# A change to a kernel

A Trainium2 kernel in raw Bass. Each change is traced through the code before it is run; then its result is given, and at the end why.

## The inputs

From the reference program:

~~~python
kernel_name = 'mk_macaron_d2_jaxref_r8_3f34ee'
~~~

The reference program's inputs, by name, type and shape:

~~~text
L0_attn_X: float32 [8, 256, 128]
L0_attn_Wq: float32 [128, 1024]
L0_attn_Wk: float32 [128, 256]
L0_attn_Wv: float32 [128, 256]
L0_attn_Wo: float32 [1024, 128]
L0_ffn_Wg: float32 [128, 8]
L0_ffn_bg: float32 [8]
L0_ffn_W0: float32 [8, 128, 512]
L0_ffn_b0: float32 [8, 512]
L0_ffn_W1: float32 [8, 128, 512]
L0_ffn_b1: float32 [8, 512]
L0_ffn_W2: float32 [8, 512, 128]
L0_ffn_b2: float32 [8, 128]
L1_attn_w: float32 [128]
L1_attn_u: float32 [128]
L1_attn_rk: float32 [128]
L1_attn_rv: float32 [128]
L1_attn_rr: float32 [128]
L1_attn_crk: float32 [128]
L1_attn_crr: float32 [128]
L1_attn_Wk: float32 [128, 128]
L1_attn_Wv: float32 [128, 128]
L1_attn_Wr: float32 [128, 128]
L1_attn_Wck: float32 [512, 128]
L1_attn_Wcv: float32 [128, 512]
L1_attn_Wcr: float32 [128, 128]
L1_attn_ln1_g: float32 [128]
L1_attn_ln1_b: float32 [128]
L1_attn_ln2_g: float32 [128]
L1_attn_ln2_b: float32 [128]
L1_ffn_W1: float32 [8, 128, 512]
L1_ffn_b1: float32 [8, 512]
L1_ffn_W2: float32 [8, 512, 128]
L1_ffn_b2: float32 [8, 128]
L1_ffn_gate_W: float32 [128, 8]
L1_ffn_shared_W: float32 [128, 128]
L1_ffn_shared_b: float32 [128]
L1_ffn_gamma: float32 [128]
L1_ffn_beta: float32 [128]
~~~

## The kernel

This version passes the check below. Parts that the changes do not touch are left out, as marked.

~~~python
import concourse.bass as bass
from concourse import mybir
from contextlib import ExitStack
F32 = mybir.dt.float32
R32 = mybir.dt.float32r
U32 = mybir.dt.uint32
I32 = mybir.dt.int32
ALU = mybir.AluOpType
ACT = mybir.ActivationFunctionType
AX = mybir.AxisListType
P = 128
B, T, D = 8, 256, 128
NT = B * T // P
NBLK = 4
TPB = NT // NBLK
BC = TPB * P
E = 8
HC = 4
EPS = 1e-5
TS = P
NTILE = (2 * NT * P + E * (TS - 1)) // TS
NA = -(-NTILE // 2) * 2
SLOTS_BASE = 2 * NT * P
WSLOTS, XSLOTS, PIECES, LAG = 5, 6, 4, 3
PLACES, PLAG, OUT, HIDS = 7, 7, 4, 12
GLU_COLS = 3 * 512 + 2 * HC + 1
# ... lines 27 to 44 left out
class Moe:
    def __init__(self, name, gated):
        self.name, self.gated = name, gated
        self.ups = 2 if gated else 1
        self.cols = GLU_COLS if gated else MLP_COLS
        self.places = WSLOTS if gated else PLACES
# ... lines 51 to 54 left out
        self.combine_scale = 0.5 if gated else 1.0
        self.func = ACT.Silu if gated else ACT.Gelu
def turns_of(slots, i):
    return len(range(i, NTILE, slots))
def signals_of_one_use(kind, what):
    if kind in ("glu", "mlp"):
        per = {"_up": HC * NTILE, "_act": HC * NTILE, "_hid": HC * NTILE, "_dn": HC * NTILE, "_gT": NTILE, "_xt": NTILE,
               "_ysb": NTILE, "_yT": NTILE, "_yo": NTILE, "_xn_out": 16 * NBLK, "_logits": 1, "_scattered": 16 * NTILE, "_incl": 1, "_offs": 1,
               "_te": 1, "_pos": 1, "_onehot": PIECES, "_table": 1, "_idx": 1, "_gap": 1, "_tanh": 1}
        places = WSLOTS if kind == "glu" else PLACES
        for i in range(places):
            per[f"_w_in{i}"] = 16 * turns_of(places, i)
        for i in range(XSLOTS):
# ... lines 68 to 77 stand in the diff
    def __init__(self, kind, use, moe_use):
        self.kind, self.use, self.moe_use = kind, use, moe_use
    def shared(self, what):
        return self.kind in ("glu", "mlp") and what not in OF_ONE_KIND
    def __add__(self, what):
        return ("moe" if self.shared(what) else self.kind) + what
    def at(self, what, value):
        return value + (self.moe_use if self.shared(what) else self.use) * signals_of_one_use(self.kind, what)
def later(value):
    return not isinstance(value, int) or value > 0
def build_program(nc, x_in, glu_pack, glu_gate, glu_gate_b, mlp_pack, mlp_gate, mlp_shared, mlp_rows,
                  attn_pack, rwkv_pack, rwkv_cols, out, stages=("glu", "attn", "glu", "mlp", "rwkv", "mlp")):
    ctx = ExitStack()
    with ctx:
# ... lines 92 to 94 left out
        def sem(name):
            if name not in sems:
                sems[name] = ctx.enter_context(nc.semaphore(name))
            return sems[name]
        x_tok = sb("x_tok", [P, NT, D])
        ident = sb("ident", [P, P])
# ... lines 101 to 105 left out
        rstd = sb("rstd", [P, SLOTS, TPB])
        scale_in = sb("scale_in", [P, NBLK, TPB])
        shift_in = sb("shift_in", [P, NBLK, TPB])
# ... lines 109 to 117 left out
        banks = [ctx.enter_context(nc.psum_tensor(f"bank{i}", [P, 512], F32)) for i in range(8)]
# ... lines 119 to 136 left out
        gate_raw = {"glu": sb("glu_gate_raw", [P, E]), "mlp": sb("mlp_gate_raw", [P, E])}
# ... lines 138 to 140 left out
        half_gamma = sb("half_gamma", [P, D])
# ... lines 142 to 148 left out
        rank = sb("rank", [P, E, NT])
        place = sb("place", [P, 2, E, NT])
# ... lines 151 to 156 left out
        pos = sb("pos", [P, 2, NT])
        pos_i = sb("pos_i", [P, 2 * NT], I32)
        pos_a = sb("pos_a", [P, 2 * NT], I32)
        pos_b = sb("pos_b", [P, 2 * NT], I32)
        sidx = sb("sidx", [P, NA], U32)
        gidx = sb("gidx", [P, NA], U32)
        gap = sb("gap", [P, NT])
        tanh_gap = sb("tanh_gap", [P, NT])
        w_tok = sb("w_tok", [P, 2, NT])
# ... lines 166 to 169 left out
        al = sb("attn_lo", [P, OCOL], R32)
        row_at = sb("row_at", [P, 2])
        key_at = sb("key_at", [P, KEYS])
        seen = sb("seen", [P, 3, KEYS])
# ... lines 174 to 185 stand in the diff
            ("kd", [P, 2, 2, XAW], F32), ("vd", [P, 2, TPB, 2, 2, HD], F32),
            ("q_sb", [P, 2, 2 * QB, 2, 4, QW], F32), ("k_sb", [P, 2, 2 * QB, 2, 2, KEYS], F32),
# ... lines 188 to 193 stand in the diff
        def overlapped(x):
            first = x[:, :, 0:WK]
            return bass.AP(first.tensor, first.offset, [list(first.ap[0]), list(first.ap[1]), [QW, QB], [1, WK]])
        (xa, xb_f, xin, kf, vf, rf, mm, t1, t2, ss, aa, qf, zf, relu, kc, sig, outs) = shared_place(
            ("xa", [P, 2, 2, T + 1], F32), ("xb", [P, 2, 2, T + 1], F32), ("xin", [P, NT, D], F32),
            ("kf", [P, B, T], F32), ("vf", [P, B, T], F32), ("rf", [P, B, T], F32), ("mm", [P, B, T + 1], F32),
            ("t1", [P, B, T], F32), ("t2", [P, B, T], F32), ("ss", [P, B, T + 1], F32), ("aa", [P, B, T + 1], F32),
            ("qf", [P, B, T], F32), ("zf", [P, B, T], F32), ("relu", [P, 2, BC], F32), ("kc", [P, 4, BC], F32), ("sig", [P, 2, BC], F32),
            ("outs", [P, 2, BC], F32))
        order = [(Stage(kind, stages[:n].count(kind), sum(k in ("glu", "mlp") for k in stages[:n])), kind)
                 for n, kind in enumerate(stages)]
        def prepared(n):
            return n > 0 and order[n][1] == "rwkv" and order[n - 1][1] == "mlp"
        def feeds(n):
            return n + 1 < len(order) and prepared(n + 1)
        def x_done(n):
            return sem("x_loaded") if n < 0 else sem(order[n][0] + "_x_done")
        def x_at(n, blocks):
            return 16 * NBLK if n < 0 else order[n][0].at("_x_done", blocks)
        chain = [0]
        def link(ins):
            chain[0] += 1
            ins.then_inc(sem("dve_chain"), 1)
            nc.vector.wait_ge(sem("dve_chain"), chain[0])
        block = ctx.enter_context(nc.Block())
        def rstd_pool(pool, st, name, n, slot=0):
            pool.wait_ge(sem(st + name + "_var"), st.at(name + "_var", n + 1))
            pool.tensor_tensor(rstd[:, slot, :], var_eps[:, slot, :], neghalf[:, :], ALU.pow).then_inc(
# ... lines 222 to 226 left out
        def moments(v, st, name, src, slot=0):
            for t in range(TPB):
                ins = nc.vector.bn_stats(stats[:, slot, t, :], src(t))
            link(ins)
            for t in range(TPB):
                ins = nc.vector.bn_aggr(meanvar[:, slot, t, :], stats[:, slot, t, :])
            link(ins)
            nc.vector.tensor_scalar_add(var_eps[:, slot, :], meanvar[:, slot, :, 1], EPS).then_inc(
                sem(st + name + "_var"), 1)
        def normalise(v, st, name, src, n, slot=0, dst=None):
# ... lines 237 to 242 left out
        def layernorm(v, st, name, src, n, dst=None):
# ... lines 244 to 257 left out
        def zero_values(sp):
            sp.wait_ge(sem("zero_rows_set"), 1)
            runs = 2 * NBLK * 2
            for first, count in ((0, LEFT), (LEFT + T, XAW - LEFT - T)):
                sp.dma_start(bass.AP(v_rows, first * 256, [[XAW * 256, runs], [256, count], [1, 256]]),
                             zero_rows[0:runs, :].unsqueeze(1).broadcast_to([runs, count, 256])).then_inc(
                    sem("v_zero"), 16)
        def moe_sp(sp, n, st, m):
            for b in range(NBLK):
                sp.wait_ge(sem(st + "_in_norm"), st.at("_in_norm", b + 1))
                sp.dma_start(xn_dram.ap().rearrange("(p t) d -> p t d", p=P)[:, TPB * b:TPB * (b + 1), :],
                             xm_tok[:, TPB * b:TPB * (b + 1), :]).then_inc(sem(st + "_xn_out"), 16)
# ... lines 270 to 279 left out
            sp.wait_ge(sem(st + "_scattered"), st.at("_scattered", 16 * NTILE))
# ... lines 281 to 285 left out
            for b in range(NBLK):
                src = y_dram.ap()[0:2 * NT * P, :].rearrange("(k p t) d -> p k t d", k=2, p=P)[:, :, TPB * b:TPB * (b + 1), :]
                for k in range(2):
                    sp.dma_start(y_in[:, k, TPB * b:TPB * (b + 1), :], src[:, k, :, :]).then_inc(
                        sem(st + f"_y_in{k}{b}"), 16)
# ... lines 291 to 298 left out
        def scatter(pool, n, st, m, j):
            pool.wait_ge(sem(st + "_yo"), st.at("_yo", j + 1))
            pool.indirect_dma_start(
                out=y_dram.ap()[0:2 * NT * P, :], out_offset=bass.IndirectOffsetOnAxis(ap=sidx[:, j:j + 1], axis=0),
                in_=yo[:, j, :], in_offset=None, bounds_check=SLOTS_BASE - 1, oob_is_err=False).then_inc(
                sem(st + "_scattered"), 16)
# ... lines 305 to 314 left out
        def moe_pool(pool, n, st, m):
# ... lines 316 to 318 left out
                    sem(st + "_in_rstd"), 1)
            pool.wait_ge(sem(st + "_xn_out"), st.at("_xn_out", 16 * NBLK))
            pool.wait_ge(sem(st + "_idx"), st.at("_idx", 1))
            for j in range(NTILE):
# ... lines 323 to 390 stand in the diff
                                               rstd[:, OUT_SLOT + b, :], ALU.mult, ALU.mult).then_inc(
# ... lines 392 to 398 stand in the diff
        def moe_act(act, n, st, m):
            def enter(b):
                act.wait_ge(sem(st + "_xT"), st.at("_xT", b + 1))
                act.activation(xT_sb[:, b, :], TRS[b % 2][:, :], ACT.Copy).then_inc(sem(st + "_xT_sb"), 1)
            def norm(b):
                act.wait_ge(sem(st + "_in_shift"), st.at("_in_shift", b + 1))
                for t in range(TPB):
                    ins = act.activation(xm_tok[:, TPB * b + t, :], x_tok[:, TPB * b + t, :], ACT.Identity,
                                         bias=shift_in[:, b, t:t + 1], scale=scale_in[:, b, t:t + 1])
# ... lines 408 to 414 left out
            act.activation(tanh_gap[:, :], gap[:, :], ACT.Tanh, scale=0.5).then_inc(sem(st + "_tanh"), 1)
            if not m.gated:
                for b in range(NBLK):
                    act.wait_ge(sem(st + "_shared"), st.at("_shared", b + 1))
                    act.activation(sh_tok[:, TPB * b:TPB * (b + 1), :],
                                   banks[b][:, :].rearrange("p (t d) -> p t d", d=D), ACT.Gelu).then_inc(
                        sem(st + "_shared_act"), 1)
            (gated_tiles_act if m.gated else plain_tiles_act)(act, n, st, m)
            tail_act(act, n, st, m)
        def gated_tiles_act(act, n, st, m):
            def tile_in(j):
# ... lines 426 to 428 left out
                act.activation(xt[:, j % 2, :], XT, ACT.Copy).then_inc(sem(st + "_xt"), 1)
            def chunk(j, c):
# ... lines 431 to 434 left out
                act.activation(act_ring[:, k % 4, :], banks[k % 4][:, 0:TS], m.func,
                               bias=weight(m, j, m.bias_act + c, 1)).then_inc(sem(st + "_act"), 1)
            def tile_out(j):
# ... lines 438 to 440 left out
                act.activation(yt[:, j % 2, :], YD[j % 2], ACT.Identity,
                               bias=weight(m, j, m.bias_out, 1)).then_inc(sem(st + "_ysb"), 1)
# ... lines 443 to 453 left out
        def plain_tiles_act(act, n, st, m):
            def tile_in(j):
# ... lines 456 to 458 left out
                act.activation(xt[:, j % 4, :], turned_in(j), ACT.Copy).then_inc(sem(st + "_xt"), 1)
            def chunk(j, c):
# ... lines 461 to 464 left out
                act.activation(hid[:, k % HIDS, :], banks[j % 3][:, c * TS:(c + 1) * TS], m.func,
                               bias=weight(m, j, m.bias_act + c, 1)).then_inc(sem(st + "_hid"), 1)
            def tile_out(j):
# ... lines 468 to 470 left out
                act.activation(yt[:, j % 3, :], YD[j % 2], ACT.Identity,
                               bias=weight(m, j, m.bias_out, 1)).then_inc(sem(st + "_ysb"), 1)
# ... lines 473 to 482 left out
        def moe_pe(pe, n, st, m):
            g = "glu" if m.gated else "mlp"
            def enter(b):
# ... lines 486 to 488 left out
                for t in range(TPB):
                    ins = nc.tensor.transpose(TRS[b % 2][:, t * P:(t + 1) * P], xm_tok[:, TPB * b + t, :], ident[:, :])
                ins.then_inc(sem(st + "_xT"), 1)
            def gates(b):
                pe.wait_ge(sem(st + "_xT_sb"), st.at("_xT_sb", b + 1))
                for t in range(TPB):
                    at = (TPB * b + t) * E
# ... lines 496 to 502 stand in the diff
            else:
                pe.wait_ge(sem("first_gate_in"), 32)
            def warm(times):
                for _ in range(times):
                    nc.tensor.matmul(banks[4][:, 0:P], ident[:, :], ident[:, :], start=True, stop=True)
# ... lines 508 to 515 left out
            def shared(b):
                nc.tensor.matmul(banks[b][:, :], ones_sq[0:1, :], shared_row[0:1, :], start=True, stop=False)
                for t in range(TPB):
                    ins = nc.tensor.matmul(banks[b][:, t * P:(t + 1) * P], xT_sb[:, b, t * P:(t + 1) * P],
                                           shared_raw[:, 0:D], start=False, stop=t == TPB - 1)
                ins.then_inc(sem(st + "_shared"), 1)
            if not m.gated:
                shared(0)
            pe.wait_ge(sem(st + "_incl"), st.at("_incl", 1))
            nc.tensor.matmul(OFFS, tri[:, :], incl[:, :, NT - 1], start=True, stop=True)
            nc.tensor.matmul(TOTS, ones_sq[:, :], incl[:, :, NT - 1], start=True, stop=True).then_inc(
                sem(st + "_offs"), 1)
            if not m.gated:
                shared(1)
                shared(2)
            for i in range(PIECES):
                pe.wait_ge(sem(st + "_onehot"), st.at("_onehot", i + 1))
                for q in range(2 * NT // PIECES):
                    u = 2 * NT // PIECES * i + q
                    ins = nc.tensor.matmul(TABLE, oh_b[:, u, :], oh_a[:, u, :], start=u == 0, stop=u == 2 * NT - 1)
            ins.then_inc(sem(st + "_table"), 1)
# ... lines 537 to 542 stand in the diff
                pe.wait_ge(sem(st + f"_xg_in{slot}"), st.at(f"_xg_in{slot}", 16 * (j // XSLOTS + 1)))
                if j:
                    pe.wait_ge(sem(st + "_xt"), st.at("_xt", j))
                nc.tensor.transpose(XT, xg[:, j, :], ident[:, :]).then_inc(sem(st + "_gT"), 1)
            def up(j, c):
# ... lines 548 to 553 left out
                nc.tensor.matmul(banks[k % 4][:, TS:2 * TS], weight(m, j, c * P, P), xt[:, j % 2, :],
                                 start=True, stop=True)
                nc.tensor.matmul(banks[k % 4][:, 0:TS], weight(m, j, 512 + c * P, P), xt[:, j % 2, :],
                                 start=True, stop=True).then_inc(sem(st + "_up"), 1)
            def down(k):
# ... lines 559 to 562 left out
                nc.tensor.matmul(YD[j % 2], weight(m, j, 1024 + c * P, P), hid[:, k % 4, :],
                                 start=c == 0, stop=c == HC - 1).then_inc(sem(st + "_dn"), 1)
            def tile_out(j):
                pe.wait_ge(sem(st + "_ysb"), st.at("_ysb", j + 1))
                if j:
                    pe.wait_ge(sem(st + "_yo"), st.at("_yo", j))
                nc.tensor.transpose(YO, yt[:, j % 2, :], ident[:, :]).then_inc(sem(st + "_yT"), 1)
# ... lines 570 to 584 left out
        def plain_tiles_pe(pe, n, st, m):
            def tile_in(j):
                slot = j % XSLOTS
                pe.wait_ge(sem(st + f"_xg_in{slot}"), st.at(f"_xg_in{slot}", 16 * (j // XSLOTS + 1)))
                if j == 2:
                    pe.wait_ge(sem(st + "_shared_act"), st.at("_shared_act", NBLK))
                if j - 3 >= OUT:
                    pe.wait_ge(sem(st + "_yo"), st.at("_yo", j - 2 - OUT))
                elif j >= 3:
                    pe.wait_ge(sem(st + "_xt"), st.at("_xt", j - 2))
                nc.tensor.transpose(turned_in(j), xg[:, j, :], ident[:, :]).then_inc(sem(st + "_gT"), 1)
            def up(j, c):
                slot = j % m.places
                if c == 0:
# ... lines 599 to 602 left out
                    else:
                        pe.wait_ge(sem(st + "_shared_act"), st.at("_shared_act", j + 1))
# ... lines 605 to 613 left out
            def tile_out(j):
                pe.wait_ge(sem(st + "_ysb"), st.at("_ysb", j + 1))
                if j + OUT >= NTILE:
                    pe.wait_ge(sem(st + "_yo"), st.at("_yo", j - 2))
                nc.tensor.transpose(turned_out(j), yt[:, j % 3, :], ident[:, :]).then_inc(sem(st + "_yT"), 1)
# ... lines 619 to 638 left out
        def masks(v):
# ... lines 640 to 642 left out
            for r in range(1, 4):
                link(nc.vector.tensor_scalar(row_at[:, 1:2], row_at[:, 0:1], float(QW), float(-QW),
                                             ALU.is_ge, ALU.mult))
                link(nc.vector.tensor_tensor(row_at[:, 0:1], row_at[:, 0:1], row_at[:, 1:2], ALU.add))
# ... lines 647 to 649 left out
            link(nc.vector.tensor_tensor(seen[:, 2, :], seen[:, 0, :], seen[:, 1, :], ALU.mult))
            for q in range(2):
                link(nc.vector.tensor_scalar(seen[:, q, :], key_at[:, :], float(SINK + LEFT - QW * q), None, ALU.is_ge))
                link(nc.vector.tensor_tensor(seen[:, q, :], seen[:, q, :], seen[:, 2, :], ALU.mult))
# ... lines 654 to 656 left out
            nc.vector.tensor_scalar(mask[:, :, :], seen[:, :, :], -1.0, -HIDDEN, ALU.add, ALU.mult).then_inc(
                sem("mask_ready"), 1)
        def constants(v):
            v.wait_ge(sem("small_in"), 16 * 9)
            nc.vector.tensor_scalar(one_minus[:, :], mix_cols[:, C_RK:C_RK + 5], -1.0, 1.0, ALU.mult, ALU.add)
            nc.vector.tensor_scalar_mul(half_u[:, :], mix_cols[:, C_U:C_U + 1], 0.5)
            nc.vector.tensor_scalar_mul(half_gamma[:, :], half_gamma[:, :], 0.5)
            nc.vector.tensor_scalar_mul(half_beta[:, :], half_beta[:, :], 0.5).then_inc(sem("const_ready"), 1)
            v.wait_ge(sem("const_ready"), 1)
        def moe_dve(v, n, st, m):
# ... lines 667 to 672 stand in the diff
                v.wait_ge(sem(st + "_in_rstd"), st.at("_in_rstd", b + 1))
                nc.vector.scalar_tensor_tensor(shift_in[:, b, :], meanvar[:, b % 2, :, 0], -1.0, scale_in[:, b, :],
                                               ALU.mult, ALU.mult).then_inc(sem(st + "_in_shift"), 1)
            enter_moments(0)
# ... lines 677 to 680 left out
            wide, flip = [P, E, NT], "p e t -> p t e"
            def by_token(x):
                return x.unsqueeze(1).broadcast_to(wide)
            weights8 = w8[:, :].unsqueeze(2).broadcast_to(wide)
# ... lines 685 to 687 left out
            lg = banks[5][:, 0:NT * E].rearrange("p (t e) -> p e t", e=E)
            if m.gated:
                link(nc.vector.tensor_tensor(logits[:, :, :], lg, gate_bias[:, :].unsqueeze(2).broadcast_to(wide),
                                             ALU.add))
# ... lines 692 to 732 left out
            per = 2 * NT // PIECES
            for i in range(PIECES):
# ... lines 735 to 740 left out
                nc.vector.tensor_tensor(oh_a[:, us, :], eq_a[:, us, :], code[:, us].unsqueeze(2).broadcast_to(hi),
                                        ALU.mult).then_inc(sem(st + "_onehot"), 1)
            v.wait_ge(sem(st + "_table"), st.at("_table", 1))
            link(nc.vector.tensor_scalar(sidx[:, :], TABLE, -1.0, float(SLOTS_BASE), ALU.mult, ALU.add))
            nc.vector.tensor_scalar(gidx[:, :], sidx[:, :], NT * P - 1, None, ALU.bitwise_and).then_inc(sem(st + "_idx"), 1)
# ... lines 746 to 749 left out
            if not m.gated:
                for b in range(NBLK):
                    tb = slice(TPB * b, TPB * (b + 1))
                    v.wait_ge(sem(st + "_shared_act"), st.at("_shared_act", b + 1))
# ... lines 754 to 758 left out
            def chunk(j, c):
                k = HC * j + c
                v.wait_ge(sem(st + "_act"), st.at("_act", k + 1))
                if k >= 4:
                    v.wait_ge(sem(st + "_dn"), st.at("_dn", k - 3))
                nc.vector.scalar_tensor_tensor(
                    hid[:, k % 4, :], banks[k % 4][:, TS:2 * TS], weight(m, j, m.bias_lin + c, 1),
                    act_ring[:, k % 4, :], ALU.add, ALU.mult).then_inc(sem(st + "_hid"), 1)
            def tile_out(j):
                v.wait_ge(sem(st + "_yT"), st.at("_yT", j + 1))
                nc.vector.tensor_copy(yo[:, j, :], YO if m.gated else turned_out(j)).then_inc(sem(st + "_yo"), 1)
            late = 2 if m.gated else OUT
            for j in range(NTILE):
                if m.gated:
# ... lines 773 to 776 left out
                if m.gated:
                    chunk(j, 2)
                    chunk(j, 3)
                if n == 0 and 8 <= j < 8 + 2 * OCOL // 512:
                    attn_weight(j - 8)
                if feeds(n) and 8 <= j < 8 + 11:
# ... lines 783 to 793 stand in the diff
            out_moments(1)
            out_shift(0)
            out_moments(2)
            out_shift(1)
            out_add(0)
            out_moments(3)
            out_shift(2)
            out_add(1)
            out_shift(3)
            out_add(2)
            out_add(3)
# ... lines 805 to 841 left out
        def attn_pool(pool, n, st, m):
            if n:
                pool.wait_ge(x_done(n - 1), x_at(n - 1, NBLK))
# ... lines 845 to 851 left out
            def normal(u):
                pool.wait_ge(sem(st + "_rowinv"), st.at("_rowinv", u + 1))
                pr = probs[0:ROWS, u % 4, :, :]
                pool.tensor_tensor(pr, pr, rowinv[0:ROWS, u % 4, :].unsqueeze(2).broadcast_to([ROWS, 8, KEYS]),
                                   ALU.mult).then_inc(sem(st + "_probs"), 1)
# ... lines 857 to 864 left out
        def attn_act(act, n, st, m):
            def enter(i):
# ... lines 867 to 869 left out
                act.activation(xa_h[:, :], banks[7][:, :], ACT.Copy).then_inc(sem(st + "_xh"), 1)
# ... lines 871 to 897 left out
            def turned(u):
# ... lines 899 to 901 left out
                act.activation(probsT[:, u % 2, :], banks[2 + u % 2][:, 0:4 * ROWS], ACT.Copy).then_inc(
                    sem(st + "_probsT_read"), 1)
            def mixed(u):
                i, q = u // QB, u % QB
                act.wait_ge(sem(st + "_y"), st.at("_y", u + 1))
                if q == 0 and i:
                    act.wait_ge(sem(st + "_wo_T"), st.at("_wo_T", i))
                act.activation(y_sb[:, :, :, q * QW:(q + 1) * QW].rearrange("p s j w -> p (s j) w"),
                               banks[4][:, 0:4 * ROWS].rearrange("p (g w) -> p g w", w=QW), ACT.Copy).then_inc(
                    sem(st + "_y_read"), 1)
            def leave(i):
                act.wait_ge(sem(st + "_wo_T"), st.at("_wo_T", i + 1))
                act.activation(wo_T[:, :], banks[7][:, :], ACT.Copy).then_inc(sem(st + "_wo_T_read"), 1)
# ... lines 915 to 941 left out
        def attn_pe(pe, n, st, m):
            def enter(i):
# ... lines 944 to 946 left out
                if i >= 3:
                    pe.wait_ge(x_done(n), x_at(n, i - 2))
# ... lines 949 to 997 left out
            def mix(u):
                i, q = u // QB, u % QB
                if q % VG == 0:
                    per = 128 if q == 0 else 64
                    pe.wait_ge(sem(st + f"_v_in{i % 2}{q // VG}"), per * (i // 2 + 1))
# ... lines 1003 to 1011 left out
            def leave(i):
                pe.wait_ge(sem(st + "_y_read"), st.at("_y_read", QB * (i + 1)))
                pe.wait_ge(sem(st + "_xl"), st.at("_xl", min(i + 3, NBLK)))
                if i:
                    pe.wait_ge(x_done(n), x_at(n, i))
# ... lines 1017 to 1024 left out
            if n:
                pe.wait_ge(x_done(n - 1), x_at(n - 1, NBLK))
# ... lines 1027 to 1048 left out
            mix(PAIRS - 3)
            turn(PAIRS - 1)
            mix(PAIRS - 2)
            mix(PAIRS - 1)
# ... lines 1053 to 1062 stand in the diff
                v.wait_ge(sem(st + "_xh"), st.at("_xh", i + 1))
                nc.vector.tensor_tensor(xa_l[:, :], banks[7][:, :], xa_h[:, :].bitcast(F32), ALU.subtract).then_inc(
                    sem(st + "_xl"), 1)
            def project(i, item):
                number = NI * i + ITEMS.index(item)
# ... lines 1068 to 1074 left out
            def key_windows(i, p2):
# ... lines 1076 to 1078 left out
                for h in range(2):
# ... lines 1080 to 1082 left out
                    nc.vector.tensor_copy(own[:, :, :, 0:SINK],
                                          dense[:, :, LEFT:LEFT + SINK].unsqueeze(2).broadcast_to([HD, 2, QB, SINK]))
# ... lines 1085 to 1105 left out
            def leave(i):
                v.wait_ge(sem(st + "_wo"), st.at("_wo", i + 1))
                xb = x_tok[:, TPB * i:TPB * (i + 1), :]
                nc.vector.tensor_tensor(xb, xb, banks[7][:, :].rearrange("p (t d) -> p t d", d=D),
                                        ALU.add).then_inc(x_done(n), 1)
# ... lines 1111 to 1142 left out
        def rwkv_weight(i):
            nc.vector.wait_ge(sem("rwkv_in"), 16)
            if i < 10:
                side, j = divmod(i, 5)
                lo, hi = ((KW, VW), (VW, RW), (RW, CKW), (CKW, CRW), (CRW, CVW))[j]
                scale = mix_cols[:, C_RK + j:C_RK + j + 1] if side == 0 else one_minus[:, j:j + 1]
# ... lines 1149 to 1152 left out
        def rwkv_sp(sp, n, st, m):
            if not prepared(n):
                if n:
                    sp.wait_ge(x_done(n - 1), x_at(n - 1, NBLK))
# ... lines 1157 to 1161 left out
        def rwkv_pool(pool, n, st, m):
            if n and not prepared(n):
                pool.wait_ge(x_done(n - 1), x_at(n - 1, NBLK))
            def first_powers(b):
                pool.wait_ge(sem(st + "_in_var"), st.at("_in_var", b + 1))
                pool.tensor_tensor(rstd2[:, b, :, :], var2[:, b, :, :],
                                   neghalf[:, :].unsqueeze(1).broadcast_to([P, 2, TPB]), ALU.pow).then_inc(
                    sem(st + "_in_rstd"), 1)
            def residual(b):
                pool.wait_ge(sem(st + "_in_rstd"), st.at("_in_rstd", b + 1))
                for t in range(TPB):
                    ins = pool.tensor_scalar(xin[:, TPB * b + t, :], x_tok[:, TPB * b + t, :],
                                             meanvar[:, IN_SLOT + b, t, 0:1], rstd2[:, b, 0, t:t + 1], ALU.subtract, ALU.mult)
                ins.then_inc(sem(st + "_xin"), 1)
            def sum_and_difference(b):
                pool.wait_ge(sem(st + "_aa"), st.at("_aa", b + 1))
                pool.tensor_tensor(zf[:, seqs(b), :], vf[:, seqs(b), :], aa[:, seqs(b), 0:T], ALU.subtract)
                pool.tensor_tensor(vf[:, seqs(b), :], vf[:, seqs(b), :], aa[:, seqs(b), 0:T], ALU.add).then_inc(
                    sem(st + "_va"), 1)
            def second_power(b):
                rstd_pool(pool, st, "_ln2", b, 2)
            def outer_residual(b):
                pool.wait_ge(sem(st + "_x1"), st.at("_x1", b + 1))
# ... lines 1185 to 1205 stand in the diff
                for b in range(1, NBLK):
                    residual(b)
            else:
                residual(0)
# ... lines 1210 to 1216 left out
        def rwkv_act(act, n, st, m):
            def enter(b):
# ... lines 1219 to 1221 left out
                act.activation(xa[:, b % 2, :, 1:T + 1], two(banks[6][:, :]), ACT.Identity, scale=mix_cols[:, C_G1:C_G1 + 1],
                               bias=mix_cols[:, C_B1:C_B1 + 1]).then_inc(sem(st + "_xa"), 1)
            def take(b, j):
                dst, scale = ((kf, 1.0), (vf, 0.25), (rf, 1.0))[j]
                act.wait_ge(sem(st + "_kvr"), st.at("_kvr", 3 * b + j + 1))
                act.activation(dst[:, seqs(b), :], two(banks[j][:, :]), ACT.Copy, scale=scale).then_inc(
# ... lines 1228 to 1235 left out
            def shares(b):
                act.wait_ge(sem(st + "_clip"), st.at("_clip", CLIPS.index((b, 1)) + 1))
                act.activation(qf[:, seqs(b), :], kf[:, seqs(b), :], ACT.Tanh, scale=0.5, bias=half_u[:, :]).then_inc(
                    sem(st + "_q"), 1)
            def gate(b):
                act.wait_ge(sem(st + "_kvr_read"), st.at("_kvr_read", 3 * b + 3))
                act.activation(rf[:, seqs(b), :], rf[:, seqs(b), :], ACT.Tanh, scale=0.5).then_inc(sem(st + "_gate"), 1)
            def second(b):
# ... lines 1244 to 1246 left out
                act.activation(xb_f[:, b % 2, :, 1:T + 1], two(banks[6][:, :]), ACT.Identity,
                               scale=mix_cols[:, C_G2:C_G2 + 1], bias=mix_cols[:, C_B2:C_B2 + 1]).then_inc(
# ... lines 1249 to 1257 left out
            def out_gate(b):
                act.wait_ge(sem(st + "_cr"), st.at("_cr", b + 1))
                if b >= 2:
                    act.wait_ge(sem(st + "_out"), st.at("_out", b - 1))
                act.activation(sig[:, b % 2, :], banks[2][:, :], ACT.Tanh, scale=0.5).then_inc(sem(st + "_sig"), 1)
# ... lines 1263 to 1322 left out
        def rwkv_pe(pe, n, st, m):
# ... lines 1324 to 1373 left out
            def down(b, c):
                k = HC * b + c
                pe.wait_ge(sem(st + "_kc"), st.at("_kc", k + 1))
                if c == 0 and b:
                    pe.wait_ge(sem(st + "_out"), st.at("_out", b))
# ... lines 1379 to 1383 left out
            if n and not prepared(n):
                pe.wait_ge(x_done(n - 1), x_at(n - 1, NBLK))
# ... lines 1386 to 1420 left out
        def rwkv_dve(v, n, st, m):
            w_cols = mix_cols[:, C_W:C_W + 1].broadcast_to([P, T])
            def stats_in(b):
                v.wait_ge(x_done(n - 1), x_at(n - 1, b + 1))
# ... lines 1425 to 1431 left out
                nc.vector.tensor_scalar(var2[:, b, 1, :], meanvar[:, IN_SLOT + b, :, 1], 1.0 + EPS, EPS * EPS, ALU.mult,
                                        ALU.add).then_inc(sem(st + "_in_var"), 1)
# ... lines 1434 to 1471 left out
            def gated(b):
# ... lines 1473 to 1478 left out
                nc.vector.scalar_tensor_tensor(z, rf[:, seqs(b), :], 1.0, z, ALU.add, ALU.mult).then_inc(sem(st + "_z"), 1)
            def first_sum(b):
# ... lines 1481 to 1483 left out
                nc.vector.tensor_tensor(x1, x1, banks[7][:, :].rearrange("p (t d) -> p t d", d=D), ALU.add).then_inc(
# ... lines 1485 to 1492 left out
            def leave(b):
                v.wait_ge(sem(st + "_cv"), st.at("_cv", HC * (b + 1)))
                v.wait_ge(sem(st + "_sig"), st.at("_sig", b + 1))
                nc.vector.scalar_tensor_tensor(outs[:, b % 2, :], sig[:, b % 2, :], 1.0, banks[5][:, :], ALU.add,
                                               ALU.mult).then_inc(sem(st + "_out"), 1)
                v.wait_ge(sem(st + "_out"), st.at("_out", b + 1))
                v.wait_ge(sem(st + "_x_x1"), st.at("_x_x1", b + 1))
                xb = x_tok[:, TPB * b:TPB * (b + 1), :]
                nc.vector.tensor_tensor(xb, xb, outs[:, b % 2, :].rearrange("p (t d) -> p t d", d=D), ALU.add).then_inc(
# ... lines 1502 to 1505 left out
            if prepared(n):
                out_moments, out_shift, out_add = plain_tail_dve(v, n - 1, order[n - 1][0], MLP)
# ... lines 1508 to 1568 left out
        GLU, MLP = Moe("glu", True), Moe("mlp", False)
# ... lines 1570 to 1574 left out
        def _(sp):
# ... lines 1576 to 1579 left out
            sp.dma_start(gate_raw["glu"][:, :], glu_gate).then_inc(sem("first_gate_in"), 16)
            sp.dma_start(gate_bias[:, :], glu_gate_b.broadcast_to([P, E])).then_inc(sem("first_gate_in"), 16)
            sp.dma_start(gate_raw["mlp"][:, :], mlp_gate).then_inc(sem("small_in"), 16)
            sp.dma_start(shared_raw[:, :], mlp_shared).then_inc(sem("small_in"), 16)
            sp.dma_start(half_gamma[:, :], mlp_rows[0:1, :].broadcast_to([P, D])).then_inc(sem("small_in"), 16)
            sp.dma_start(half_beta[:, :], mlp_rows[1:2, :].broadcast_to([P, D])).then_inc(sem("small_in"), 16)
# ... lines 1586 to 1590 left out
            for b in range(NBLK):
                sp.wait_ge(x_done(len(order) - 1), x_at(len(order) - 1, b + 1))
                sp.dma_start(out.rearrange("b (t p) d -> p (b t) d", p=P)[:, TPB * b:TPB * (b + 1), :],
                             x_tok[:, TPB * b:TPB * (b + 1), :]).then_inc(sem("stored"), 16)
            sp.wait_ge(sem("stored"), 16 * NBLK)
        @block.gpsimd
        def _(pool):
            pool.memset(ident[:, :], 0.0).then_inc(sem("ident_zero"), 1)
# ... lines 1599 to 1625 left out
        def _(act):
# ... lines 1627 to 1629 left out
        def _(pe):
# ... lines 1631 to 1634 left out
        def _(v):
# ... lines 1636 to 1640 left out
def _layout(i):
# ... lines 1642 to 1646 left out
    def pack(ups, down, biases):
        per = []
# ... lines 1649 to 1651 left out
        return np.ascontiguousarray(np.concatenate(per, axis=1))
    glu = pack([a("L0_ffn_W0"), a("L0_ffn_W1")], a("L0_ffn_W2"), [a("L0_ffn_b0"), a("L0_ffn_b1"), a("L0_ffn_b2")])
# ... lines 1654 to 1679 left out
~~~

## The check

Each version is built for the chip and then run in the instruction-level simulator with its race detector on. The run must end, and the outputs must be finite and agree with the reference within bounds. A version can fail by a data race, a semaphore race, a deadlock, NaN or inf, wrong values, a read of memory that it has not written, or a refusal by the build. The simulator fills memory that was never written with NaN and refuses most reads of bytes that still belong to an earlier tile.

## Change 1, to the kernel above

~~~diff
--- before.py
+++ after.py
@@ -68,10 +68,9 @@
             per[f"_xg_in{i}"] = 16 * turns_of(XSLOTS, i)
         for b in range(NBLK):
             per[f"_y_in0{b}"] = per[f"_y_in1{b}"] = 16
-        per["_y_first"] = per["_y_sum"] = NBLK - 1
         return per.get(what, NBLK)
     return NBLK
-OF_ONE_KIND = ("_act", "_shared", "_shared_act", "_out_var", "_out_rstd", "_out_shift", "_out_norm", "_out_gamma") + tuple(
+OF_ONE_KIND = ("_act", "_shared", "_shared_act", "_out_var", "_out_rstd", "_out_shift", "_out_norm") + tuple(
     f"_w_in{i}" for i in range(PLACES))
 OUT_SLOT, IN_SLOT, SLOTS = 3, 3 + NBLK, 3 + 2 * NBLK
 class Stage:
@@ -174,12 +173,12 @@
         def shared_place(*tensors):
             with ExitStack() as place:
                 return [place.enter_context(nc.sbuf_tensor(n, s, d)) for n, s, d in tensors]
-        xm_tok, xT_sb, wt, eq_a, oh_a, oh_b, xg, xt, act_ring, hid, yt, yo, y_in, sh_tok, mix_w, cv_w = shared_place(
-            ("xm_tok", [P, NT, D], F32), ("xT_sb", [P, NBLK, BC], F32), ("weights", [P, WSLOTS, GLU_COLS], F32),
+        wt, eq_a, oh_a, oh_b, xg, xt, act_ring, hid, yt, yo, diag, y_in, sh_tok, mix_w, cv_w = shared_place(
+            ("weights", [P, WSLOTS, GLU_COLS], F32),
             ("eq_a", [P, 2 * NT, NA], F32), ("oh_a", [P, 2 * NT, NA], R32), ("oh_b", [P, 2 * NT, P], R32),
             ("xg", [P, NTILE, D], F32), ("xt", [P, 4, TS], F32), ("act_ring", [P, 4, TS], F32),
             ("hid", [P, HIDS, TS], F32), ("yt", [P, 3, TS], F32), ("yo", [P, NTILE, D], F32),
-            ("y_in", [P, 2, NT, D], F32), ("sh_tok", [P, NT, D], F32),
+            ("diag", [P, 2, NT, P], F32), ("y_in", [P, 2, NT, D], F32), ("sh_tok", [P, NT, D], F32),
             ("mix_w", [P, 2, 1024], F32), ("cv_w", [P, 512], F32))
         xa_h, xa_l, kd, vd, q_sb, k_sb, v_sb, y_sb, scores, probs, probsT, rowmax, rowsum, rowinv, wo_T = shared_place(
             ("xa_hi", [P, BC], R32), ("xa_lo", [P, BC], R32),
@@ -188,6 +187,8 @@
             ("v_sb", [P, 2, 2, QB, 2, P], F32), ("y_sb", [P, 2, 8, QPAD], F32),
             ("scores", [P, 2, 8, KEYS], F32), ("probs", [P, 4, 8, KEYS], F32), ("probsT", [P, 2, 4 * ROWS], F32),
             ("rowmax", [P, 2, 8], F32), ("rowsum", [P, 2, 8], F32), ("rowinv", [P, 4, 8], F32), ("wo_T", [P, BC], F32))
+        xm_tok = diag[:, 0, :, :]
+        xT_sb = diag[:, 1, :, :].rearrange("p (b t) d -> p b (t d)", b=NBLK)
         zero_rows = y_in[:, 1, 0:2, :].rearrange("p t d -> p (t d)")
         attn_raw = y_in[:, 0, :, :].rearrange("p t d -> p (t d)")[:, 0:OCOL]
         rwkv_in = y_in[:, 0, :, :].rearrange("p t d -> p (t d)")[:, 0:RWKV_COLS]
@@ -323,68 +324,63 @@
                 gather(pool, n, st, m, j)
             for j in range(NTILE):
                 scatter(pool, n, st, m, j)
-            sums_pool(pool, n, st, m)
             if not m.gated and not feeds(n):
-                power, gamma = plain_tail_pool(pool, n, st)
-                power(0)
-                power(1)
-                gamma(0)
-                power(2)
-                gamma(1)
-                power(3)
-                gamma(2)
-                gamma(3)
+                power = plain_tail_pool(pool, n, st)
+                for b in range(NBLK):
+                    power(b)
         def tail_block(b):
             return slice(TPB * b, TPB * (b + 1))
-        def sums_pool(pool, n, st, m):
-            onto = x_tok if m.gated else sh_tok
-            for b in range(1, NBLK):
-                tb = tail_block(b)
-                pool.wait_ge(sem(st + "_y_first"), st.at("_y_first", b))
-                pool.tensor_tensor(onto[:, tb, :], onto[:, tb, :], y_in[:, 0, tb, :], ALU.add).then_inc(
-                    sem(st + "_y_sum"), 1)
         def plain_tail_pool(pool, n, st):
             def power(b):
                 rstd_pool(pool, st, "_out", b, OUT_SLOT + b)
-            def gamma(b):
-                tb = tail_block(b)
-                pool.wait_ge(sem(st + "_out_norm"), st.at("_out_norm", b + 1))
-                pool.tensor_tensor(sh_tok[:, tb, :], sh_tok[:, tb, :],
-                                   half_gamma[:, :].unsqueeze(1).broadcast_to([P, TPB, D]), ALU.mult).then_inc(
-                    sem(st + "_out_gamma"), 1)
-            return power, gamma
+            return power
+        def tail_banks(m):
+            return banks[0:4] if m.gated else [banks[3], banks[4], banks[5], banks[7]]
         def tail_act(act, n, st, m):
-            for b in range(1, NBLK):
-                act.wait_ge(sem(st + f"_y_in0{b}"), st.at(f"_y_in0{b}", 16))
-                for t in range(TPB * b, TPB * (b + 1)):
-                    ins = act.activation(y_in[:, 0, t, :], y_in[:, 0, t, :], ACT.Copy, scale=w_tok[:, 0, t:t + 1])
-                ins.then_inc(sem(st + "_y_first"), 1)
+            for b in range(NBLK):
+                for k in range(2):
+                    for t in range(TPB * b, TPB * (b + 1)):
+                        ins = act.activation(diag[:, k, t, :], ident[:, :], ACT.Copy, scale=w_tok[:, k, t:t + 1])
+                ins.then_inc(sem(st + "_diag"), 1)
             if m.gated:
                 return
             for b in range(NBLK):
                 act.wait_ge(sem(st + "_out_shift"), st.at("_out_shift", b + 1))
                 for t in range(TPB):
-                    at = sh_tok[:, TPB * b + t, :]
-                    ins = act.activation(at, at, ACT.Identity, bias=shift_in[:, b, t:t + 1],
-                                         scale=rstd[:, OUT_SLOT + b, t:t + 1])
+                    ins = act.activation(sh_tok[:, TPB * b + t, :], tail_banks(m)[b][:, t * P:(t + 1) * P], ACT.Identity,
+                                         bias=shift_in[:, b, t:t + 1], scale=rstd[:, OUT_SLOT + b, t:t + 1])
                 ins.then_inc(sem(st + "_out_norm"), 1)
-        def mixed(v, n, st, m, b):
-            onto = x_tok if m.gated else sh_tok
-            for k in range(2):
-                if k == 0 and b:
-                    v.wait_ge(sem(st + "_y_sum"), st.at("_y_sum", b))
-                    continue
-                v.wait_ge(sem(st + f"_y_in{k}{b}"), st.at(f"_y_in{k}{b}", 16))
-                for t in range(TPB * b, TPB * (b + 1)):
-                    ins = nc.vector.scalar_tensor_tensor(onto[:, t, :], y_in[:, k, t, :], w_tok[:, k, t:t + 1],
-                                                         onto[:, t, :], ALU.mult, ALU.add)
-                if k == 0:
-                    link(ins)
-            return ins
+        def tail_pe(pe, n, st, m):
+            into = tail_banks(m)
+            pe.wait_ge(sem(st + "_yo"), st.at("_yo", NTILE))
+            if not m.gated:
+                for b in range(NBLK):
+                    nc.tensor.matmul(into[b][:, :], ident[:, :], sh_tok[:, tail_block(b), :], start=True, stop=False)
+            pe.wait_ge(sem(st + "_scattered"), st.at("_scattered", 16 * NTILE))
+            for _ in range(10):
+                nc.tensor.matmul(banks[6][:, 0:P], ident[:, :], ident[:, :], start=True, stop=True)
+            for b in range(NBLK):
+                pe.wait_ge(sem(st + "_diag"), st.at("_diag", b + 1))
+                for k in range(2):
+                    pe.wait_ge(sem(st + f"_y_in{k}{b}"), st.at(f"_y_in{k}{b}", 16))
+                    for t in range(TPB):
+                        u = TPB * b + t
+                        ins = nc.tensor.matmul(into[b][:, t * P:(t + 1) * P], diag[:, k, u, :], y_in[:, k, u, :],
+                                               start=m.gated and k == 0 and t == 0, stop=k == 1 and t == TPB - 1)
+                ins.then_inc(sem(st + "_sum"), 1)
+        def gated_tail_dve(v, n, st, m):
+            def out_add(b):
+                tb = tail_block(b)
+                v.wait_ge(sem(st + "_sum"), st.at("_sum", b + 1))
+                nc.vector.tensor_tensor(x_tok[:, tb, :], x_tok[:, tb, :],
+                                        tail_banks(m)[b][:, :].rearrange("p (t d) -> p t d", d=D), ALU.add).then_inc(
+                    x_done(n), 1)
+                v.wait_ge(x_done(n), x_at(n, b + 1))
+            return out_add
         def plain_tail_dve(v, n, st, m):
             def out_moments(b):
-                link(mixed(v, n, st, m, b))
-                moments(v, st, "_out", lambda t: sh_tok[:, TPB * b + t, :], OUT_SLOT + b)
+                v.wait_ge(sem(st + "_sum"), st.at("_sum", b + 1))
+                moments(v, st, "_out", lambda t: tail_banks(m)[b][:, t * P:(t + 1) * P], OUT_SLOT + b)
             def out_shift(b):
                 v.wait_ge(sem(st + "_out" + "_rstd"), st.at("_out_rstd", b + 1))
                 nc.vector.scalar_tensor_tensor(shift_in[:, b, :], meanvar[:, OUT_SLOT + b, :, 0], -1.0,
@@ -392,7 +388,9 @@
                     sem(st + "_out_shift"), 1)
             def out_add(b):
                 tb = tail_block(b)
-                v.wait_ge(sem(st + "_out_gamma"), st.at("_out_gamma", b + 1))
+                v.wait_ge(sem(st + "_out_norm"), st.at("_out_norm", b + 1))
+                link(nc.vector.tensor_tensor(sh_tok[:, tb, :], sh_tok[:, tb, :],
+                                             half_gamma[:, :].unsqueeze(1).broadcast_to([P, TPB, D]), ALU.mult))
                 nc.vector.tensor_tensor(x_tok[:, tb, :], x_tok[:, tb, :], sh_tok[:, tb, :], ALU.add).then_inc(
                     x_done(n), 1)
             return out_moments, out_shift, out_add
@@ -496,7 +494,7 @@
                     ins = nc.tensor.matmul(banks[5][:, at:at + E], xT_sb[:, b, t * P:(t + 1) * P], gate_raw[g][:, :],
                                            start=True, stop=True)
                 return ins
-            if n:
+            if n and not order[n - 1][1] == "glu":
                 pe.wait_ge(x_done(n - 1), x_at(n - 1, NBLK))
             if n:
                 pe.wait_ge(sem("const_ready"), 1)
@@ -537,6 +535,7 @@
             if not m.gated:
                 shared(3)
             (gated_tiles_pe if m.gated else plain_tiles_pe)(pe, n, st, m)
+            tail_pe(pe, n, st, m)
         def gated_tiles_pe(pe, n, st, m):
             def tile_in(j):
                 slot = j % XSLOTS
@@ -667,6 +666,8 @@
             def tokens(b):
                 return lambda t: x_tok[:, TPB * b + t, :]
             def enter_moments(b):
+                if n and order[n - 1][1] == "glu":
+                    gated_tail_dve(v, n - 1, order[n - 1][0], GLU)(b)
                 v.wait_ge(x_done(n - 1), x_at(n - 1, b + 1))
                 moments(v, st, "_in", tokens(b), b % 2)
             def enter_norm(b):
@@ -783,11 +784,7 @@
                     rwkv_weight(j - 8)
             for j in range(NTILE - late, NTILE):
                 tile_out(j)
-            if m.gated:
-                for b in range(NBLK):
-                    mixed(v, n, st, m, b).then_inc(x_done(n), 1)
-                return
-            if feeds(n):
+            if m.gated or feeds(n):
                 return
             out_moments, out_shift, out_add = plain_tail_dve(v, n, st, m)
             out_moments(0)
@@ -1053,10 +1050,16 @@
             leave(NBLK - 1)
         def attn_dve(v, n, st, m):
             def enter(i):
+                if i == 0 and order[n - 1][1] == "glu":
+                    out_add = gated_tail_dve(v, n - 1, order[n - 1][0], GLU)
+                    out_add(0)
                 v.wait_ge(x_done(n - 1), x_at(n - 1, i + 1))
                 if i >= 2:
                     v.wait_ge(sem(st + "_xT"), st.at("_xT", i - 1))
                 moments(v, st, "_in", lambda t: x_tok[:, TPB * i + t, :])
+                if i == 0 and order[n - 1][1] == "glu":
+                    for b in range(1, NBLK):
+                        out_add(b)
                 normalise(v, st, "_in", lambda t: x_tok[:, TPB * i + t, :], i, 0,
                           lambda t: xn_tok[:, i % 2, t, :]).then_inc(sem(st + "_in_norm"), 1)
             def low(i):
@@ -1185,21 +1188,17 @@
                 xb, x1 = x_tok[:, TPB * b:TPB * (b + 1), :], xin[:, TPB * b:TPB * (b + 1), :]
                 pool.tensor_tensor(xb, xb, x1, ALU.add).then_inc(sem(st + "_x_x1"), 1)
             if prepared(n):
-                power, gamma = plain_tail_pool(pool, n - 1, order[n - 1][0])
+                power = plain_tail_pool(pool, n - 1, order[n - 1][0])
                 power(0)
                 power(1)
-                gamma(0)
                 power(2)
-                gamma(1)
             first_powers(0)
             for x, value in ((xa[:, :, :, 0:1], 0.0), (xb_f[:, :, :, 0:1], 0.0), (mm[:, :, 0:1], NEG_INF),
                              (ss[:, :, 0:1], 1.0), (aa[:, :, 0:1], 0.0)):
                 pool.memset(x, value).then_inc(sem(st + "_pad"), 1)
             if prepared(n):
                 power(3)
-                gamma(2)
                 first_powers(1)
-                gamma(3)
                 first_powers(2)
                 residual(0)
                 first_powers(3)
~~~

### Trace

1. Hunks in order.
- The count and `OF_ONE_KIND` hunks drop `_y_first`, `_y_sum` and `_out_gamma`.
- The `shared_place` hunk moves `xm_tok` and `xT_sb` into views of a new `diag [P,2,NT,P]`, placed after `yo`.
- The Pool hunk drops the sums and gamma.
- `tail_act` builds diagonals, and plain stages normalise out of PSUM.
- `tail_pe` is new: banks 0-3 gated, 3/4/5/7 plain, warming on bank 6, semaphores `_diag` and `_sum`.
- `gated_tail_dve` is new; the plain DVE tail reads PSUM and does gamma.
- The `moe_pe` entry wait is skipped after a glu.
- `enter_moments` and the attention `enter` take over the glu's `x_done`; `moe_dve` returns early; the rwkv Pool drops gamma.

2. Semaphore totals. `_diag` and `_sum` are not in `per`, so `per.get(what, NBLK)` gives 4. Both are shared names, `moe_diag` and `moe_sum`. Each MoE stage increments each 4 times, at `ins.then_inc` once per b. At `moe_use` 3 the waits are 13..16, matching. `x_done` of a glu still gets 4, all from DVE.

3. Space and addresses. NTILE = (4096+1016)//128 = 39 and NA = 40. The old `xm_tok` (8192 bytes) plus `xT_sb` (8192) equals `diag` (2·16·128·4 = 16384). The total does not grow. `weights` now starts 16384 lower, and `y_in` onward stays where it was. With the place's base as 0: weights 0..30912, yo 89280..109248, diag 109248..125632.

4. Does the shift expose the rwkv pads, which Pool writes before the mlp tail ends? `xa` and `xb` sit at 0..8240, now over `weights` rather than `xm_tok`. The memsets follow `power(0..2)`, which wait on `_out_var`, set by DVE after `_sum`. PE reached `_sum` after all its tiles and after `_diag`, and ACT issues the diagonals after its last bias reads. The weight readers are finished. `mm`, `ss` and `aa` lie at 41024..82080, over oh_a, oh_b, xg, xt and a little of act_ring, all consumed by the tiles. `diag` covers part of kc, sig and outs, written only well after the tail.

5. Do the diagonals overwrite live `xm_tok` or `xT_sb`? `xm_tok` is read by the `_xn_out` DMAs and by PE transposes. Pool waits `16 * NBLK` on `_xn_out` before gathers, PE waits `_xg_in`, and ACT's tiles follow PE. `xT_sb` feeds gates and `shared(b)`, issued on PE before the tiles; MATMULs complete in program order. Closed by `_dn`-dependent ACT work ahead of `tail_act`.

6. Next use of those bytes, stage 2 (glu) to stage 3 (mlp). `norm(b)` writes `xm_tok` block b, which is `diag[:,0,4b..4b+3]`. It waits `_in_shift` b+1, which DVE raises after `out_add(b)` waited `_sum` b+1; `_sum` is on the last of block b's 8 matmuls. `xT_sb[:, b, :]` is `diag[:,1]` of the same block and is written later. Both match block for block.

7. Operands of the diagonals. `w_tok[:, k, ...]` is made on DVE ahead of the tiles. In plain stages PE waits `_yo` for j ≥ 7 and for the last OUT tiles, so ACT's last tile follows DVE's weights. `ident` was used by PE long before. ACT scale as a per-partition operand was in the removed code too.

8. PSUM flags. Gated block 0: k=0,t=0 has start and clears the bits of the whole bank on all quadrants; t=1..3 find clear bits and overwrite; k=1, t=0..3 add. The Trainium skill's PSUM page gives this idiom: `first_mm` once per bank, disjoint columns afterwards. Plain: the identity matmul starts over all 512 columns and the 8 products add. `sh_tok` is [P,4,128] against a 512-column output; the element counts agree, 512 fp32, one bank. `y_in` is finite over all partitions, so zero times an off-diagonal value stays zero: all 4096 rows are scattered before the `_y_in` loads.

9. Bank conflicts in the tail. PE waits `_yo` at NTILE before any tail matmul; every ACT and DVE tile read precedes it. DVE `bn_stats` on bank b follows `_sum`; ACT's read of that bank follows `_out_shift`. PE is by then on other banks. `out_add` gives DVE one PSUM input only, legal. ACT's overwrite of `sh_tok` follows PE's read of it through `_sum`. Gamma in place is followed by `link`, then the add.

10. Removed PE wait after a glu. Could stage 3's PE write banks 0-3 while DVE still reads sums 1..3? `warm` writes bank 4 and `gates` writes bank 5, both free after `_yo`. `enter(b)` writes `TRS[b % 2]`, whose bank is in the left-out lines; a bank among 0-3 could collide, but no printed line shows that. `shared(0)` writes bank 0, and its `xT_sb` block 0 follows `out_add(0)`. `shared(1)` follows `_incl`, which needs logits of all blocks, hence all four `out_add`.

11. Deadlock by deferring `x_done`. Attention: `out_add(0)`, `moments`, then `out_add(1..3)`, then `normalise`, which needs Pool's rstd. Pool waits `x_done` at 4, already raised before DVE blocks on it. In stage 3, `out_add(b)` needs only `_sum` and earlier DVE work; Pool's printed entry power ends in `_in_rstd`. PE reaches `_sum` from `_yo`, `_scattered`, `_diag` and `_y_in`, none needing the next stage. For feeds, ACT's `_out_shift` wait is met by `rwkv_dve`.

12. rwkv reuse of banks 3,4,5,7. ACT's `tail_act` precedes `rwkv_act`. The printed writes to 5 and 7 feed `leave` and `first_sum`, behind ACT reads of `_kvr` banks 0-2. Bank 6 is only warmed in the tail, and `residual(0)` follows `power(3)`, hence `_sum` 4.

13. Weighing. No printed line shows a fault. The riskiest new access is the glu sum left in banks 0-3 into the next stage, closed for `shared` by the `_in_norm`/`_incl` chain and for attention by PE's `x_done` wait at NBLK; the unseen `TRS` bank is the residue. The forecast is a pass; a data race there would be the likeliest failure.

Verdict before the run: it passes the check (chance of passing: 75 in 100).

### Result

The version passed the check. It also gave the right result on a Trainium2 chip.

## Why change 1 passed

A near version failed with a data race:

~~~text
RaceCondition: Single-core race (core 0)
WRITE(xb) without proper synchronization with prior op READ(diag) which is PE instruction #2573, but this WRITE is only synchronized with PE instructions through #2572.
Prior Instruction I-12204 :  PE Matmult wait:S[moe_y_in03]>=48 out=[dt.float32@bank7_set:[[512, 128], [1, 128]]] in=[dt.float32@y_in_set+1536:[[4096, 128], [1, 128]], dt.float32@diag_set+1536:[[4096, 128], [1, 128]]] start_tensor_calc=False stop_tensor_calc=False tile_size=(128, 128) tile_position=(0, 0) 
Current Instruction I-3631 :  PL Memset out=[dt.float32@xb_set:[[1028, 128], [257, 4]]] mode=Const constant=0  update:S[rwkv_pad]++1
~~~

From that version to this one:

~~~diff
--- before.py
+++ after.py
@@ -174,10 +174,10 @@
             with ExitStack() as place:
                 return [place.enter_context(nc.sbuf_tensor(n, s, d)) for n, s, d in tensors]
-        diag, wt, eq_a, oh_a, oh_b, xg, xt, act_ring, hid, yt, yo, y_in, sh_tok, mix_w, cv_w = shared_place(
-            ("diag", [P, 2, NT, P], F32), ("weights", [P, WSLOTS, GLU_COLS], F32),
+        wt, eq_a, oh_a, oh_b, xg, xt, act_ring, hid, yt, yo, diag, y_in, sh_tok, mix_w, cv_w = shared_place(
+            ("weights", [P, WSLOTS, GLU_COLS], F32),
             ("eq_a", [P, 2 * NT, NA], F32), ("oh_a", [P, 2 * NT, NA], R32), ("oh_b", [P, 2 * NT, P], R32),
             ("xg", [P, NTILE, D], F32), ("xt", [P, 4, TS], F32), ("act_ring", [P, 4, TS], F32),
             ("hid", [P, HIDS, TS], F32), ("yt", [P, 3, TS], F32), ("yo", [P, NTILE, D], F32),
-            ("y_in", [P, 2, NT, D], F32), ("sh_tok", [P, NT, D], F32),
+            ("diag", [P, 2, NT, P], F32), ("y_in", [P, 2, NT, D], F32), ("sh_tok", [P, NT, D], F32),
             ("mix_w", [P, 2, 1024], F32), ("cv_w", [P, 512], F32))
         xa_h, xa_l, kd, vd, q_sb, k_sb, v_sb, y_sb, scores, probs, probsT, rowmax, rowsum, rowinv, wo_T = shared_place(
~~~

The easiest place to break is early rwkv setup. With `prepared(n)`, Pool runs `power(0)` to `power(2)`, then `first_powers(0)` and the pad memsets, before `power(3)`. By the code, `power(2)` shows only that `_sum` reached 3, so block 3's products in `tail_pe` may still be reading `diag`.

The near version put `diag` first in its shared place, at the bytes where `xa` begins and `xb` follows it. Its message names the pair: the Memset of `xb`, against a PE Matmult on bank 7, block 3's bank in `tail_banks`. That Matmult reads `diag_set+1536`, which is k=0, u=12 and the first product of block 3. Ordering reached only #2572; the reader was #2573. With the place's base as 0, that piece is bytes 6144 to 6656, and an `xb` pad lies at 6184.

The passing version keeps the Pool order and moves `diag` behind `yo`, to about 109248..125632. The early pads then fall on `wt` and other tile buffers. Their last PE reads precede the tail matmuls, and the PSUM page states that matmuls complete in program order. `residual(0)`, which writes `xin`, stands after `power(3)`. The deciding rule, from the message, is that a write must be ordered after every earlier read of its bytes. The simulator reported no race, and the chip run gave the right result.

The trace in hindsight. Step 4 decided it: it placed the `xa` and `xb` pads over `weights` and had the tiles finished before `_sum`. Step 13 nevertheless named the glu sums as the riskiest access.

Step 4 is false in "a little of act_ring": at its own offsets `act_ring` is 79552..81600, wholly inside 41024..82080, and 480 bytes of `hid` are covered too. Its "all consumed by the tiles" does not hold for `oh_a` and `oh_b`, which the `TABLE` matmuls read before the tiles; PE issues those earlier still, so the order stands. Step 12 is false in "The printed writes to 5 and 7": the printed lines are DVE reads, `banks[5]` in `leave` and `banks[7]` in `first_sum`; the PE writes are left out.

Step 5 leaned on the left-out `_dn` waits, and step 10 left the `TRS` banks open. The pass shows no race there in the simulator.

To carry over. When a buffer in overlaid storage gains a late reader, compare its bytes with the next stage's earliest writes, and where they share bytes check that the writes' wait covers the last read of those bytes and not merely the read of an earlier block.
